# A change to a kernel

A Trainium2 kernel in raw Bass. Each change is traced through the code before it is run; then its result is given, and at the end why.

## The inputs

From the reference program:

~~~python
kernel_name = 'mk_recurrent_d2_jaxref_r4_d6d27f'
~~~

The reference program's inputs, by name, type and shape:

~~~text
L0_attn_x: float32 [4, 1024, 256]
L0_attn_proj_mat: float32 [16, 128]
L0_attn_wq: float32 [256, 256]
L0_attn_bq: float32 [256]
L0_attn_wk: float32 [256, 256]
L0_attn_bk: float32 [256]
L0_attn_wv: float32 [256, 256]
L0_attn_bv: float32 [256]
L0_attn_wo: float32 [256, 256]
L0_attn_bo: float32 [256]
L0_attn_ln1_g: float32 [256]
L0_attn_ln1_b: float32 [256]
L0_attn_w1: float32 [256, 1024]
L0_attn_b1: float32 [1024]
L0_attn_w2: float32 [1024, 256]
L0_attn_b2: float32 [256]
L0_attn_ln2_g: float32 [256]
L0_attn_ln2_b: float32 [256]
L0_ffn_W_r: float32 [256, 256]
L0_ffn_W_k: float32 [256, 256]
L0_ffn_W_v: float32 [256, 256]
L0_ffn_mu_r: float32 [256]
L0_ffn_mu_k: float32 [256]
L1_attn_W_in: float32 [1024, 256]
L1_attn_conv_w: float32 [512, 4]
L1_attn_conv_b: float32 [512]
L1_attn_W_xproj: float32 [48, 512]
L1_attn_W_dt: float32 [512, 16]
L1_attn_b_dt: float32 [512]
L1_attn_A_log: float32 [512, 16]
L1_attn_D_skip: float32 [512]
L1_attn_W_out: float32 [256, 512]
L1_ffn_gate_W: float32 [256, 8]
L1_ffn_gate_b: float32 [8]
L1_ffn_W1: float32 [8, 256, 512]
L1_ffn_b1: float32 [8, 512]
L1_ffn_W2: float32 [8, 512, 256]
L1_ffn_b2: float32 [8, 256]
L1_ffn_ln_gamma: float32 [256]
L1_ffn_ln_beta: float32 [256]
~~~

## The kernel

This version passes the check below. Parts that the changes do not touch are left out, as marked.

~~~python
import numpy as np
from contextlib import ExitStack
import concourse.bass as bass
from concourse import mybir
F32 = mybir.dt.float32
BF16 = mybir.dt.bfloat16
I32 = mybir.dt.int32
ALU = mybir.AluOpType
ACT = mybir.ActivationFunctionType
AX = mybir.AxisListType
B, L, D = 4, 1024, 256
P = 128
TB = L // P
NT = B * TB
KD = D // P
CH = 512
NC_ = L // CH
# ... lines 18 to 24 left out
E, HE = 8, 512
# ... lines 26 to 47 left out
def phase_a(nc, g):
# ... lines 49 to 53 left out
    ctx = ExitStack()
    with ctx:
        def sb(name, shape, dt=F32):
            return ctx.enter_context(nc.sbuf_tensor(name, shape, dt))
        def sem(name):
            return ctx.enter_context(nc.semaphore(name))
# ... lines 60 to 71 left out
        ident = sb("ident_a", [P, P])
# ... lines 73 to 86 left out
        x2T = sb("x2T", [P, KD, L])
        qkh = sb("qkh", [P, MF, CH])
# ... lines 89 to 96 stand in the diff
        xr = sb("xr", [P, KD, L])
        xk = sb("xk", [P, KD, L])
        kr = sb("kr", [P, KD, L])
        lgT = xr[0:E, 0, :]
        W = [ctx.enter_context(nc.psum_tensor(f"work{i}", [P, 2 * CH], F32)) for i in range(3)]
        kvp = ctx.enter_context(nc.psum_tensor("kvp", [P, CH], F32))
        atp = ctx.enter_context(nc.psum_tensor("atp", [P, CH], F32))
        sums = (kvp, atp)
        w_in = sem("w_in"); id_in = sem("ident_in"); c_in = sem("cols_in"); a_in = sem("attention_w_in"); p_in = sem("p_in")
# ... lines 106 to 112 stand in the diff
        tr_ok = sem("tr_ok"); hi_ok = sem("hi_ok"); r1_ok = sem("r1_ok"); mid_ok = sem("mid_ok"); lo_ok = sem("lo_ok")
        part_out = [sem(f"part_out{i}") for i in range(2)]; st_in = [sem(f"stack_in{i}") for i in range(2)]
        v_ok = sem("v_ok")
        turns_ok = sem("turns_ok"); rr_ok = sem("rr_ok"); ra_ok = sem("ra_ok")
        feat_ok = sem("feat_ok"); feat_used = sem("feat_used")
        kv_ok = sem("kv_ok"); kvs_ok = sem("kvs_ok"); kv_turned = sem("kv_turned"); at_ok = sem("at_ok")
        h_ok = sem("h_ok"); mix_ok = sem("mix_ok"); th_ok = sem("th_ok")
        kr_ok = sem("kr_ok"); kact_ok = sem("kact_ok"); out_ok = sem("out_ok"); g_ok = sem("g_ok")
        x1_ok = sem("x1_ok"); xnT_ok = sem("xnT_ok"); lg_ok = sem("lg_ok")
        READ = {}
# ... lines 123 to 153 left out
        with nc.Block() as block:
            @block.sync
            def _(sp):
                def load(dst, src, s=w_in):
                    sp.dma_start(dst, src).then_inc(s, 16)
                tokens = lambda ap: ap.rearrange("(t p) d -> p t d", p=P)
                matrix = lambda n: g[n].rearrange("(k p) n -> p k n", p=P)
                sp.dma_start(xin[:, :, :], tokens(g["x"][0])).then_inc(xin_in, 16)
                load(ident[:, :], g["ident"], id_in)
                with nc.allow_non_contiguous_dma(reason="vectors by channel, once"):
                    for i, n in enumerate(("bq", "bk", "ln1_g", "ln1_b", "ln2_g", "ln2_b", "mu_r", "mu_k")):
                        load(cols[:, i, :], g[n].rearrange("(k p) -> p k", p=P), c_in)
                for t, n in ((wk, "wk"), (wv, "wv"), (wq, "wq")):
                    load(t[:, :, :], matrix(n), a_in)
                for r in range(P // DH):
                    load(prj[DH * r:DH * r + DH, :], g["proj"], p_in)
                with nc.allow_non_contiguous_dma(reason="vectors by channel, once"):
                    load(b1c[:, :], g["b1"].rearrange("(k p) -> p k", p=P))
                    load(gateb[:, :], g["gate_b"].rearrange("(e a) -> e a", a=1))
                for i, n in enumerate(("bv", "bo", "b2")):
# ... lines 174 to 179 stand in the diff
                def parts_out(b, q):
                    sp.wait_ge(lo_ok, b * 4 + q + 1)
# ... lines 182 to 191 left out
                def batch(b, last):
                    for i in range(2):
                        sp.wait_ge(part_out[i], (b * 2 + 2) * 128)
                    sp.dma_start(xres[:, :, :], tokens(g["x"][b])).then_inc(xres_in, 16)
                    if not last:
                        sp.wait_ge(tr_ok, b * 6 + 4)
# ... lines 198 to 203 stand in the diff
                        parts_out(b + 1, 0)
                        parts_out(b + 1, 1)
# ... lines 206 to 208 left out
                    sp.dma_start(tokens(g["xn1_s"][b]), xh[:, :, :]).then_inc(stored, 16)
                    if not last:
                        parts_out(b + 1, 2)
                        parts_out(b + 1, 3)
                    sp.wait_ge(xnT_ok, b * NC_ + NC_)
                    sp.dma_start(g["xn1T_s"][b], kr[:, :, :]).then_inc(stored, 16)
# ... lines 215 to 217 left out
                unit_in(0, 1)
                parts_out(0, 2)
# ... lines 220 to 226 stand in the diff
                nc.gpsimd.memset(rnd[:, :], ROUND).then_inc(prep, 1)
                nc.gpsimd.memset(kv[:, :, :, :, :], 0.0).then_inc(prep, 1)
                nc.gpsimd.memset(xnT[:, :, 0:1], 0.0).then_inc(prep, 1)
                def low(b, q):
                    pool.wait_ge(mid_ok, b * 4 + q + 1)
                    nc.gpsimd.tensor_tensor(parts[:, q % 2, 2, :], fc[:, q % 3, :], parts[:, q % 2, 1, :], ALU.subtract).then_inc(lo_ok, 1)
                def add_bias(t, i, n, ok):
                    nc.gpsimd.tensor_tensor(t, t, bias[:, i:i + 1, :].to_broadcast([P, n, D]), ALU.add).then_inc(ok, 1)
# ... lines 235 to 244 left out
                pool.wait_ge(w_in, 16 * 12)
# ... lines 246 to 288 left out
            def _(dv):
                v_ = nc.vector
                def prepare():
# ... lines 292 to 296 left out
                    src = prj
                    for i in range(3):
                        v_.tensor_copy(prs[:, i, :], src[:, :]).then_inc(proj_split, 1)
                        if i < 2:
# ... lines 301 to 303 left out
                            src = prl
# ... lines 305 to 315 left out
                def mix(b, link, step):
                    i, k = divmod(step % (2 * KD), KD)
                    dst = (xr, xk)[i]
# ... lines 319 to 411 left out
                    v_.tensor_copy(g["lg"][:, bass.ds(b * TB, TB), :],
                                   slot(b, "gate")[:, 0:TB * E].rearrange("p (t e) -> p t e", t=TB)).then_inc(lg_ok, 1)
# ... lines 414 to 426 left out
            def _(ac):
                A = nc.scalar.activation
# ... lines 429 to 436 left out
                def before_features(b):
                    for i in range(4):
                        c = i % 2
                        if (i < 2) == (b > 0):
                            copy_transposed(b, "t", i, lambda k: x2T[:, k, c * CH:(c + 1) * CH], tr_ok,
                                            scale=lambda k: cols[:, 2, k:k + 1], bias=lambda k: cols[:, 3, k:k + 1])
# ... lines 443 to 478 left out
                def batch(b, last):
# ... lines 480 to 498 left out
                    for c in range(NC_):
                        copy_transposed(b, "xf", c, lambda k: x2T[:, k, c * CH:(c + 1) * CH], tr_ok,
                                        scale=lambda k: cols[:, 4, k:k + 1], bias=lambda k: cols[:, 5, k:k + 1])
# ... lines 502 to 523 left out
            def _(pe):
                mm = nc.tensor.matmul
# ... lines 526 to 711 left out
DI, NS, DC, DR = 512, 16, 4, 16
KI = DI // P
STEPS = KI * NS
NBB, NCB, NH, NU = 3, 4, 3, KI + 1
# ... lines 716 to 757 left out
def half_jobs():
# ... lines 759 to 761 left out
    for b in range(B):
        for i in range(STEPS):
            job = filler(b, *divmod(i, NS))
            if job and job[4] == PIECES[job[1]] - 1:
                at[job[:4]] = len(at)
# ... lines 767 to 772 stand in the diff
ND = E * D // P
def phase_me(nc, g):
    AT = half_jobs()
    with ExitStack() as ctx:
        def sb(name, shape, dt=F32):
# ... lines 778 to 784 stand in the diff
            n = int(np.prod(shape))
            v = of[:, at:at + n]
            v = v if dt is F32 else v.bitcast(dt)
            if len(shape) == 2:
                return v.rearrange("p (a b) -> p a b", b=shape[1])
            if len(shape) == 3:
                return v.rearrange("p (a b c) -> p a b c", b=shape[1], c=shape[2])
            return v
        w_in = part(early, 0, [KD, 2 * DI])
        xT = part(early, 2 * L, [KD, L])
        tapd = part(early, 4 * L, [KI, DC, P])
        sig = part(early, 6 * L, [2, L])
# ... lines 797 to 799 left out
        h = part(late, 0, [NH, L])
# ... lines 801 to 815 stand in the diff
        yT = sb("m_yT", [P, KI, L])
        bc = sb("m_bc", [2 * NS, L])
        dr = sb("m_dr", [2 * DR, L])
        so = sb("m_so", [P, TB, D])
        pos = sb("pos", [P, 2, NT], I32)
        ent = sb("ent", [P, 2, NT, 4], I32)
# ... lines 822 to 824 left out
        b1c = sb("e_b1c", [P, E * HE // P])
# ... lines 826 to 829 left out
        ones3 = sb("e_ones3", [3, P], BF16)
        taken = [0]
        def table(shape, dt=F32):
# ... lines 833 to 839 left out
        oh = table([NT, E]); tot = table([E, NT]); inc = table([E, NT]); a8 = table([NT, E]); cnt = table([4, E])
        jge = table([NTILE, E]); jf = table([NTILE]); posf = table([NT])
        tri = table([P]); ones = table([P]); ipad = table([NTILE, 4], I32)
# ... lines 843 to 845 left out
        def tile(shape):
# ... lines 847 to 849 left out
            return part(late, at, shape)
        rr = tile([NR, 2 * D]); out1 = tile([3, 2 * D]); mx = tile([4, 2 * D])
        b2 = u[:, :, :].rearrange("p m t -> p (m t)")[:, 0:E * D]
# ... lines 853 to 855 left out
        Q = [ctx.enter_context(nc.psum_tensor(f"m_Q{i}", [P, 2, CH], F32)) for i in range(4)]
        pT1, pM1, pM2, pT2 = Q
# ... lines 858 to 864 stand in the diff
        x_full = sem("m_x_full"); x_read = sem("m_x_read")
        sig_ok = sem("m_sig_ok"); silu_ok = sem("m_silu_ok"); soft_ok = sem("m_soft_ok"); dt_ok = sem("m_dt_ok"); du_ok = sem("m_du_ok")
        dA_ok = sem("m_dA_ok"); dB_ok = sem("m_dB_ok")
        h_ok = sem("m_h_ok"); pr_ok = sem("m_pr_ok"); y_full = sem("m_y_full"); yg_ok = sem("m_yg_ok")
        cst = sem("e_const"); rt = sem("e_route"); rt_pe = sem("e_route_pe"); rt_act = sem("e_route_act"); rt_ok = sem("e_route_ok")
        pads = sem("e_pads"); sc = sem("e_scattered"); ext_in = sem("e_ext_in"); bs = sem("e_bias_split"); b3_in = sem("e_bias_in")
        e_in = sem("e_small_in"); w1_in = sem("e_w1_in"); w2_in = sem("e_w2_in"); b2_in = sem("e_b2_in")
        r_in = [sem(f"e_row_in{i}") for i in range(NR)]; mx_in = [sem(f"e_mx_in{i}") for i in range(4)]
        t1 = sem("e_t1"); t1c = sem("e_t1c"); m1 = sem("e_m1"); m1c = sem("e_m1c")
        t2 = sem("e_t2"); t2c = sem("e_t2c"); m2 = sem("e_m2"); m2c = sem("e_m2c")
        row_ok = sem("e_row_ok"); r1_out = [sem(f"e_r1_out{i}") for i in range(3)]
        ln = sem("e_ln"); fn = sem("e_fn"); sl = sem("e_silu"); fin = sem("e_fin"); og_out = [sem(f"e_og_out{i}") for i in range(NF)]; f_out = sem("e_out")
        def tile_at(b, kind, m):
            return b * NQT + (TILES if b else TILES0).index((kind, m))
# ... lines 879 to 908 stand in the diff
                        sp.dma_start(g[f"ext{r}_s"].rearrange("(t p) w -> p t w", p=P), ipad).then_inc(pads, 16)
# ... lines 910 to 916 left out
                def next_input(b):
                    sp.wait_ge(x_full, AT[b - 1, "z", 3, 1] + 1)
                    sp.dma_start(xT[:, :, :], g["xn1T_s"][b]).then_inc(x_in, 16)
                def store_out(b):
                    sp.wait_ge(x_read, AT[b, "out", 0, 3] + 1)
                    sp.dma_start(g["mx_s"][b * L:(b + 1) * L, 0:D].rearrange("(t p) d -> p t d", p=P), so[:, :, :]).then_inc(stored, 16)
                def rows_in(b, i):
                    n = b * STEPS + i
                    row = lambda j: g["bc_s"][b, j:j + 1, :].to_broadcast([P, L])
                    if n >= NBB:
                        sp.wait_ge(dB_ok, n - NBB + 1)
                    sp.dma_start(bb[:, n % NBB, :], row(i % NS)).then_inc(b_in[n % NBB], 16)
# ... lines 929 to 966 left out
            def _(pool):
                nc.gpsimd.memset(xi[:, :, 0:DC - 1], 0.0).then_inc(prep, 1)
                nc.gpsimd.memset(dr[:, :], 1.0).then_inc(prep, 1)
# ... lines 970 to 972 left out
                nc.gpsimd.memset(ones[:, :], 1.0).then_inc(cst, 1)
# ... lines 974 to 976 left out
                nc.gpsimd.iota(eidx_i[:, :, :], pattern=[[0, NT], [1, E]], base=0, channel_multiplier=0).then_inc(cst, 1)
                nc.gpsimd.iota(jidx_i[:, :, :], pattern=[[1, NTILE], [0, E]], base=0, channel_multiplier=0).then_inc(cst, 1)
                for r in range(2):
                    for i in ((0, 1, 2), (1, 2))[r]:
                        nc.gpsimd.iota(ent[:, r, :, i], pattern=[[P, NT]], base=0, channel_multiplier=1).then_inc(cst, 1)
                pool.wait_ge(cst, 12)
                nc.gpsimd.memset(keep[:, :, 0:1], 0.0).then_inc(cst, 1)
                nc.gpsimd.affine_select(out=tri[:, :], in_=ones[:, :], compare_op=ALU.is_gt, fill=0.0, base=0,
                                        pattern=[[1, P]], channel_multiplier=-1).then_inc(cst, 1)
                def silu(b, kind, m):
                    q = tile_at(b, kind, m)
                    dst = (u if kind == "conv" else zs)[:, (b * KI + m) % NU, :]
                    pool.wait_ge(sig_ok, 3 * q + 3)
                    nc.gpsimd.tensor_tensor(dst, dst, sig[:, q % 2, :], ALU.mult).then_inc(silu_ok, 1)
# ... lines 991 to 996 stand in the diff
                    if n >= NH:
                        pool.wait_ge(y_full, n - NH + 1)
                    pool.wait_ge(h_ok, n + 1)
                    nc.gpsimd.tensor_tensor(pr[:, n % NH, :], h[:, n % NH, :], cb[:, n % NCB, :], ALU.mult).then_inc(pr_ok, 1)
# ... lines 1001 to 1033 left out
                        elif s == 13:
                            rate(t + 1)
# ... lines 1036 to 1041 stand in the diff
                    r, t = divmod(i, NT)
                    nc.gpsimd.indirect_dma_start(g[f"ext{r}_s"], bass.IndirectOffsetOnAxis(ap=pos[:, r, t:t + 1], axis=0),
                                                 ent[:, r, t, :], None).then_inc(sc, 16)
                for b in range(B):
                    for i in range(STEPS):
                        times_c(b, i)
# ... lines 1048 to 1055 stand in the diff
                    if n >= NR:
                        pool.wait_ge(t1, n - NR + 1)
# ... lines 1058 to 1062 left out
                pool.wait_ge(stored, 16 * B)
# ... lines 1064 to 1080 left out
                    if n >= 2 * LAG:
                        finished(n - 2 * LAG)
# ... lines 1083 to 1089 stand in the diff
                ac.wait_ge(a_ok, 2)
                def evacuate(b, kind, m, c):
# ... lines 1092 to 1094 left out
                    src = X[at % 2]
                    if kind == "x":
                        if m >= 2 or b:
                            ac.wait_ge(x_full, AT[b - (m < 2), "conv", (m - 2) % KI, 1] + 1)
# ... lines 1099 to 1106 stand in the diff
                            ac.wait_ge(yg_ok, t - NU + 1)
                        A(half(zs[:, t % NU, :], c), src[:, :], ACT.Identity).then_inc(x_read, 1)
                    elif kind == "bc":
                        if b:
                            ac.wait_ge(bc_st, 16 * b)
                        A(half(dr[0:DR, :], c), src[2 * NS:2 * NS + DR, :], ACT.Identity)
                        A(half(bc[:, :], c), src[0:2 * NS, :], ACT.Identity).then_inc(x_read, 1)
                    elif kind == "dt":
# ... lines 1115 to 1121 stand in the diff
                    else:
                        if b:
                            ac.wait_ge(stored, 16 * b)
                        A(so[:, 2 * c:2 * c + 2, :].rearrange("p t d -> p (t d)"), src[:, :], ACT.Identity).then_inc(x_read, 1)
                def sigmoid(b, kind, m, link):
                    q = tile_at(b, kind, m)
                    t = b * KI + m
                    v = sig[:, q % 2, :]
                    if link == 0:
                        ac.wait_ge(x_read, AT[b, kind, m, 1] + 1)
                        if q >= 2:
                            ac.wait_ge(silu_ok, q - 1)
                        A(v, (u if kind == "conv" else zs)[:, t % NU, :], ACT.Exp, scale=-1.0).then_inc(sig_ok, 1)
                    elif link == 1:
                        ac.wait_ge(sig_ok, 3 * q + 1)
                        A(v, v, ACT.Ln, bias=one[:, :]).then_inc(sig_ok, 1)
                    else:
                        ac.wait_ge(sig_ok, 3 * q + 2)
                        A(v, v, ACT.Exp, scale=-1.0).then_inc(sig_ok, 1)
                def softplus(t, link):
                    if link == 0:
                        ac.wait_ge(x_read, AT[t // KI, "dt", t % KI, 1] + 1)
                        A(soft[:, :], soft[:, :], ACT.Exp, scale=-1.0).then_inc(soft_ok, 1)
                    else:
                        ac.wait_ge(soft_ok, 2 * t + 1)
                        A(soft[:, :], soft[:, :], ACT.Ln, bias=one[:, :]).then_inc(soft_ok, 1)
                def decay(b, i):
                    n = b * STEPS + i
                    m = i // NS
                    ac.wait_ge(dt_ok, b * KI + m + 1)
# ... lines 1152 to 1157 stand in the diff
                        if s in (1, 2):
                            evacuate(0, "z", 0, s - 1)
# ... lines 1160 to 1265 left out
                A(ex[:, :, :], ex[:, :, :], ACT.Exp).then_inc(rt_act, 1)
                for kind, m, c in FIRST:
                    evacuate(0, kind, m, c)
                    if c and kind == "conv":
                        for link in range(3):
# ... lines 1271 to 1280 stand in the diff
                            block1(b, s)
# ... lines 1282 to 1288 left out
                ac.wait_ge(yg_ok, B * KI)
                ac.wait_ge(e_in, 64)
                def turned_in(r, n):
# ... lines 1292 to 1295 left out
                    A(xsT[:, q % 2, :], pT1[:, q % 2, 0:KD * P], ACT.Identity).then_inc(t1c, 1)
                def hidden(r, n):
# ... lines 1298 to 1301 left out
                    A(hs[:, q % 2, :], pM1[:, q % 2, :], ACT.Identity).then_inc(m1c, 1)
# ... lines 1303 to 1312 left out
                def silu(n):
                    ac.wait_ge(fn, n + 1)
                    A(f[:, n % NF, :], f[:, n % NF, :], ACT.Silu).then_inc(sl, 1)
# ... lines 1316 to 1330 left out
            def _(dv):
                v_ = nc.vector
                lg = g["lg"]
                v_.tensor_reduce(m8, lg[:, :, :], AX.X, ALU.max).then_inc(rt, 1)
# ... lines 1335 to 1346 stand in the diff
                    k[0] += 1
                    dv.wait_ge(rt, k[0])
                over_e = lambda ap, n: ap.unsqueeze(2).to_broadcast([P, n, E])
                over_t = lambda ap, n: ap.unsqueeze(1).to_broadcast([P, n, E])
                def route():
# ... lines 1352 to 1354 left out
                    step(v_.tensor_tensor(ex, ex, over_e(m8, NT), ALU.mult))
# ... lines 1356 to 1367 left out
                    for r in range(2):
# ... lines 1369 to 1375 left out
                        flat = lambda ap: ap.rearrange("p e t -> p (e t)")
# ... lines 1377 to 1390 left out
                        step(v_.tensor_scalar(jf, jf, float(E - 1), None, ALU.min))
                        step(v_.tensor_copy(texp[:, r, :], jf))
                    v_.memset(rs[:, 0, 0:1], 0.0).then_inc(rt_ok, 1)
                    dv.wait_ge(pads, 33)
                    dv.wait_ge(e_in, 64)
                    for i in range(3):
                        src = brs if i else brow
                        v_.tensor_copy(bsp[:, i, :], src[:, :]).then_inc(bs, 1)
                        if i < 2:
# ... lines 1400 to 1411 stand in the diff
                    dv.wait_ge(du_ok, t + 1)
                    if n >= 2:
                        dv.wait_ge(h_ok, n - 1)
                    v_.tensor_tensor(dB[:, n % 2, :], du[:, :], bb[:, n % NBB, :], ALU.mult).then_inc(dB_ok, 1)
                def scan(n):
                    dv.wait_ge(dA_ok, n + 1)
                    dv.wait_ge(dB_ok, n + 1)
                    if n >= NH:
                        dv.wait_ge(pr_ok, n - NH + 1)
                    v_.tensor_tensor_scan(h[:, n % NH, :], dA[:, :], dB[:, n % 2, :], 0.0, ALU.mult, ALU.add).then_inc(h_ok, 1)
                def gate(t):
                    dv.wait_ge(y_full, (t + 1) * NS)
                    dv.wait_ge(silu_ok, tile_at(t // KI, "z", t % KI) + 1)
                    if t >= KI:
# ... lines 1426 to 1438 stand in the diff
                gate(B * KI - 1)
                def boost(n):
# ... lines 1441 to 1446 left out
                    e = dv.value_load(texp[0:1, 0, n:n + 1], min_val=0, max_val=E - 1)
# ... lines 1448 to 1450 left out
                    v_.scalar_tensor_tensor(out1[:, n % 3, 0:D], m, 0.5, rr[:, n % NR, 0:D], ALU.mult, ALU.add).then_inc(row_ok, 1)
                    v_.scalar_tensor_tensor(m, m, w, rr[:, n % NR, 0:D], ALU.mult, ALU.add).then_inc(row_ok, 1)
# ... lines 1453 to 1457 left out
                def fuse(n):
# ... lines 1459 to 1462 left out
                    dst = f[:, n % NF, :]
# ... lines 1464 to 1467 left out
                def normalise(q):
# ... lines 1469 to 1476 left out
                    for i in range(GROUP):
                        dst = f[:, (q * GROUP + i) % NF, :]
# ... lines 1479 to 1481 left out
                    for i in range(GROUP):
                        dst = f[:, (q * GROUP + i) % NF, :]
                        v_.scalar_tensor_tensor(dst, dst, y[:, i:i + 1], gamma[:, 1, :], ALU.mult, ALU.add).then_inc(fn, 1)
                def finish(n):
                    dv.wait_ge(sl, n + 1)
                    dv.wait_ge(mx_in[n % 4], 16 * (n // 4) + 16)
                    dst = f[:, n % NF, :]
                    v_.tensor_tensor(dst, dst, mx[:, n % 4, 0:D], ALU.mult).then_inc(fin, 1)
                    dv.wait_ge(fin, 2 * n + 1)
                    v_.tensor_tensor(dst, dst, mx[:, n % 4, D:], ALU.add).then_inc(fin, 1)
# ... lines 1492 to 1500 left out
                    finish(n)
# ... lines 1502 to 1510 stand in the diff
                    dst = X[at % 2]
                    if piece == 0 and at >= 2:
                        pe.wait_ge(x_read, at - 1)
                    if kind in ("x", "z"):
                        pe.wait_ge(x_in, b * 16 + 16)
                        for k in range(KD):
                            ins = mm(dst[:, :], w_in[:, k, (m + KI * (kind == "z")) * P:(m + KI * (kind == "z") + 1) * P],
# ... lines 1518 to 1523 stand in the diff
                    elif kind == "bc":
                        pe.wait_ge(silu_ok, tile_at(b, "conv", 3) + 1)
                        for k in range(2 * piece, 2 * piece + 2):
                            ins = mm(dst[0:2 * NS + DR, :], w_bc[:, k, :], half(u[:, (b * KI + k) % NU, :], c),
                                     start=(k == 0), stop=(k == KI - 1), skip_group_check=True)
                    elif kind == "dt":
                        pe.wait_ge(x_read, AT[b, "bc", 0, c] + 1)
# ... lines 1531 to 1536 stand in the diff
                    if piece == PIECES[kind] - 1:
# ... lines 1538 to 1552 stand in the diff
                    ins.then_inc(y_full, 1)
                def count(r):
                    pe.wait_ge(cst, 14)
                    pe.wait_ge(rt, one_hot_at[r])
                    flat = oh.rearrange("p t e -> p (t e)")
                    mm(R0[:, 0:NT * E], tri[:, :], flat, start=True, stop=True).then_inc(rt_pe, 1)
                    mm(R1[:, 0:NT * E], ones[:, :], flat, start=True, stop=True).then_inc(rt_pe, 1)
                for kind, m, c in FIRST:
                    for piece in range(PIECES[kind]):
                        half_job(0, kind, m, c, piece)
                    if (kind, m, c) == ("x", 3, 1):
                        count(0)
                    elif (kind, m, c) == ("conv", 3, 1):
                        count(1)
                for b in range(B):
                    for i in range(STEPS):
                        n = b * STEPS + i
                        m, s = divmod(i, NS)
# ... lines 1571 to 1580 stand in the diff
                    for piece in range(2):
                        half_job(B - 1, "out", 0, c, piece)
# ... lines 1583 to 1592 left out
                def hidden(r, n):
                    q = r * NTILE + n
                    e = pe.value_load(texp[0:1, r, n:n + 1], min_val=0, max_val=E - 1)
                    if q == 0:
                        pe.wait_ge(w1_in, 16 * E)
# ... lines 1598 to 1611 left out
                def rows_out(r, n):
                    q = r * NTILE + n
                    e = pe.value_load(texp[0:1, r, n:n + 1], min_val=0, max_val=E - 1)
                    if q == 0:
                        pe.wait_ge(w2_in, 16 * E)
# ... lines 1617 to 1625 left out
                for r in range(2):
# ... lines 1627 to 1629 left out
                    for n in range(NTILE):
                        hidden_turned(r, n)
                        if n + 1 < NTILE:
                            hidden(r, n + 1)
# ... lines 1634 to 1645 stand in the diff
    [(n, "L0_attn_" + n, False) for n in ("bq", "bk", "ln1_g", "ln1_b", "ln2_g", "ln2_b", "b1", "bv", "bo", "b2",
                                          "wq", "wk", "wv", "wo", "w1", "w2", "x")]
# ... lines 1648 to 1650 left out
    + [(n, "L1_attn_" + n, False) for n in ("A_log", "conv_w", "conv_b", "b_dt", "D_skip")]
# ... lines 1652 to 1669 left out
~~~

## The check

Each version is built for the chip and then run in the instruction-level simulator with its race detector on. The run must end, and the outputs must be finite and agree with the reference within bounds. A version can fail by a data race, a semaphore race, a deadlock, NaN or inf, wrong values, a read of memory that it has not written, or a refusal by the build. The simulator fills memory that was never written with NaN and refuses most reads of bytes that still belong to an earlier tile. The race detector takes semaphore waits and drains, with what follows from them, as order. Queue order serves between TensorE's matmuls and transposes, except in the row-tile case below; on another engine it does not order a compute instruction's write after an earlier compute instruction's read, whatever the distance. It also counts as data races, when nothing orders them, two engines on one PSUM bank and 32-partition quadrant, reads included; two matmuls from different row tiles of one tiling mode into one bank and quadrant; and two Pool instructions in which different Q7 cores both read or both write the same 16 partitions, the cores being counted from each operand's start partition. A wait on an engine's compute instruction covers its earlier compute instructions. Most reads of SBUF or PSUM bytes last written under another tensor's name are refused, padding included.

## Change 1, to the kernel above

~~~diff
--- before.py
+++ after.py
@@ -89,8 +89,7 @@
         parts = qkh[:, 0:6, :].rearrange("p a t -> p (a t)").bitcast(BF16).rearrange("p (r s t) -> p r s t", r=2, s=3)
         stack = sb("stack", [P, 2, 4, L], BF16)
         v = sb("v", [P, TB, D])
-        fs = sb("fs", [P, 4, 2 * CH])
-        fc = sb("fc", [P, 4, 2 * CH])
+        fs, fc = (g["early"][:, i * 4 * L:i * 4 * L + 3 * L].rearrange("p (n t) -> p n t", t=L) for i in range(2))
         kvs = sb("kvs", [P, 2 * M])
         kv = sb("kv", [P, H // 2, 2, 2, 2 * DH])
         aT = sb("aT", [P, KD, L])
@@ -106,7 +105,7 @@
         vb_ok = sem("v_bias_ok"); xb_ok = sem("x_bias_ok"); sb_ok = sem("s_bias_ok")
         r_ok = sem("r_ok"); vv_ok = sem("vv_ok"); gl_ok = sem("gl_ok")
         proj_in = sem("proj_in"); proj_split = sem("proj_split"); prep = sem("prep")
-        xin_in = sem("xin_in"); xres_in = sem("xres_in"); stored = sem("stored")
+        xin_in = sem("xin_in"); xres_in = sem("xres_in"); stored = g["a_stored"]
         full = [sem(f"full{i}") for i in range(3)]
         dve = sem("dve_chain")
         xn_ok = sem("xn_ok"); x2_ok = sem("x2_ok"); xh_ok = sem("xh_ok"); s1_ok = sem("s1_ok")
@@ -174,6 +173,7 @@
                     load(bias[:, i, :], g[n].rearrange("(a n) -> a n", a=1).to_broadcast([P, D]))
                 for t, n in ((wo, "wo"), (wr, "W_rT"), (wkk, "W_kT"), (wvv, "W_vT"), (w1, "w1"), (w2, "w2"), (gate_w, "gate_W")):
                     load(t[:, :, :], matrix(n))
+                scan_weights(nc, g, sp)
                 sp.wait_ge(proj_split, 7)
                 for i, (p, n) in enumerate(STACK):
                     sp.dma_start(projS[p:p + n, :], prs[p:p + n, i, :]).then_inc(proj_in, 16)
@@ -198,6 +198,10 @@
                         sp.dma_start(xin[:, :, :], tokens(g["x"][b + 1])).then_inc(xin_in, 16)
                     for u in range(2, 8):
                         unit_in(b, u)
+                    if last:
+                        sp.wait_ge(feat_used, B * 32)
+                        sp.wait_ge(stored, 48 * B)
+                        first_input(g, sp)
                     sp.wait_ge(x1_ok, b + 1)
                     sp.dma_start(tokens(g["mx_s"][bass.ds(b * L, L), D:2 * D]), s1[:, :, :]).then_inc(stored, 16)
                     if not last:
@@ -220,7 +224,6 @@
                 parts_out(0, 3)
                 for b in range(B):
                     batch(b, b == B - 1)
-                sp.wait_ge(stored, 48 * B + 48)
             @block.gpsimd
             def _(pool):
                 nc.gpsimd.memset(halfpi[:, :], float(np.float32(np.pi / 2))).then_inc(prep, 1)
@@ -767,6 +770,8 @@
     for c in range(4):
         at[B - 1, "out", 0, c] = len(at)
     return at
+DRIVE = (10, 13, 13, 14)
+SKIP = 2
 NTILE = 39
 GROUP = 3
 NR, NF, LAG = 6, 9, 6
@@ -778,7 +783,7 @@
             return ctx.enter_context(nc.sbuf_tensor(name, shape, dt))
         def sem(name):
             return ctx.enter_context(nc.semaphore(name))
-        early = sb("early", [P, 4 * 2 * L])
+        early = g["early"]
         rows = sb("rows", [P, 4 * 2 * L])
         late = sb("late", [P, 10 * L])
         def part(of, at, shape, dt=F32):
@@ -801,15 +806,9 @@
         pr = part(late, 3 * L, [NH, L])
         dB = part(late, 6 * L, [2, L])
         dt = part(late, 8 * L, [2, L])
-        w_bc = sb("mw_bc", [P, KI, 2 * NS + DR])
-        w_dt = sb("mw_dt", [DR + 1, DI])
+        w_bc, w_dt, acol, taps, vecs, one, ident = (g[n] for n in ("w_bc", "w_dt", "acol", "taps", "vecs", "one", "ident_m"))
         w_out = sb("mw_out", [P, KI, D])
-        acol = sb("acol", [P, KI, NS])
-        taps = sb("taps", [P, KI, DC])
-        vecs = sb("vecs", [P, 2, KI])
-        one = sb("one", [P, 1])
-        ident = sb("ident_m", [P, P])
-        skipd = sb("skipd", [P, KI, P])
+        dus = sb("dus", [P, L])
         xi = sb("m_xi", [P, 2, DC - 1 + L])
         zs = sb("m_zs", [P, NU, L])
         u = sb("m_u", [P, NU, L])
@@ -858,7 +857,8 @@
         dA, du, _, Y = (q[:, :, :].rearrange("p a b -> p (a b)") for q in Q)
         X = [Q[2][:, i, :] for i in range(2)]
         R0, R1 = Q[3][:, 0, :], Q[3][:, 1, :]
-        w_ok = sem("m_w_in"); prep = sem("m_prep"); diag_ok = sem("m_diag"); a_ok = sem("m_a_ok"); x_in = sem("m_x_in")
+        w_ok, in_ok, x_in, a_stored = (g[n] for n in ("m_w_in", "m_in_ok", "m_x_in", "a_stored"))
+        wo_in = sem("m_wo_in"); skip_ok = sem("m_skip_ok"); dus_ok = sem("m_dus_ok"); prep = sem("m_prep"); diag_ok = sem("m_diag"); a_ok = sem("m_a_ok")
         bc_st = sem("m_bc_stored"); stored = sem("m_stored")
         b_in = [sem(f"m_b_in{i}") for i in range(NBB)]
         c_in = [sem(f"m_c_in{i}") for i in range(NCB)]
@@ -879,30 +879,16 @@
         half = lambda ap, c: ap[:, c * CH:(c + 1) * CH]
         turns_of = [len(range(i, NTILE, NR)) for i in range(NR)]
         one_hot_at = []
-        LOADS = 12
         with nc.Block() as block:
             @block.sync
             def _(sp):
-                def load(dst, src):
-                    sp.dma_start(dst, src).then_inc(w_ok, 16)
-                sp.dma_start(xT[:, :, :], g["xn1T_s"][0]).then_inc(x_in, 16)
-                load(w_in[:, :, :], g["W_inT"].rearrange("(k p) n -> p k n", p=P))
+                sp.dma_start(w_out[:, :, :], g["W_outT"].rearrange("(k p) n -> p k n", p=P)).then_inc(wo_in, 16)
                 with nc.allow_non_contiguous_dma(reason="small weights, once"):
-                    load(w_bc[:, :, 0:2 * NS], g["W_xprojT"][:, DR:].rearrange("(k p) n -> p k n", p=P))
-                    load(w_bc[:, :, 2 * NS:], g["W_xprojT"][:, 0:DR].rearrange("(k p) n -> p k n", p=P))
-                    load(w_dt[0:DR, :], g["W_dtT"])
-                    load(w_dt[DR:DR + 1, :], g["b_dt"].rearrange("(a n) -> a n", a=1))
-                    load(w_out[:, :, :], g["W_outT"].rearrange("(k p) n -> p k n", p=P))
-                    load(acol[:, :, :], g["A_log"].rearrange("(k p) n -> p k n", p=P))
-                    load(taps[:, :, :], g["conv_w"].rearrange("(k p) n -> p k n", p=P))
-                    for i, n in enumerate(("conv_b", "D_skip")):
-                        load(vecs[:, i, :], g[n].rearrange("(k p) -> p k", p=P))
-                    load(ident[:, :], g["ident"])
-                    load(one[:, :], g["ident"][0:1, 0:1].to_broadcast([P, 1]))
                     sp.dma_start(brow[:, :], g["e_b2"].rearrange("e n -> (e n)").rearrange("(p n) -> p n", p=P)).then_inc(e_in, 16)
                     sp.dma_start(b1c[:, :], g["e_b1"].rearrange("e (k p) -> p (e k)", p=P)).then_inc(e_in, 16)
                 for i, n in enumerate(("ln_gamma", "ln_beta")):
                     sp.dma_start(gamma[:, i, :], g[n].rearrange("(a n) -> a n", a=1).to_broadcast([P, D])).then_inc(e_in, 16)
+                sp.wait_ge(a_stored, 48 * B + 48)
                 sp.wait_ge(pads, 1)
                 with nc.allow_non_contiguous_dma(reason="16 bytes a row"):
                     for r in range(2):
@@ -991,6 +977,12 @@
                 def rate(t):
                     pool.wait_ge(soft_ok, 2 * t + 2)
                     nc.gpsimd.tensor_tensor(dt[:, t % 2, :], dt[:, t % 2, :], soft[:, :], ALU.add).then_inc(dt_ok, 1)
+                def drive(t):
+                    pool.wait_ge(dt_ok, t + 1)
+                    pool.wait_ge(silu_ok, tile_at(t // KI, "conv", t % KI) + 1)
+                    if t:
+                        pool.wait_ge(du_ok, t)
+                    nc.gpsimd.tensor_tensor(dus[:, :], dt[:, t % 2, :], u[:, t % NU, :], ALU.mult).then_inc(dus_ok, 1)
                 def times_c(b, i):
                     n = b * STEPS + i
                     pool.wait_ge(c_in[n % NCB], 16 * (n // NCB) + 16)
@@ -1036,6 +1028,7 @@
                 for m in range(KI):
                     silu(0, "conv", m)
                 rate(0)
+                drive(0)
                 pool.wait_ge(rt_ok, 1)
                 pool.wait_ge(pads, 33)
                 def enter(i):
@@ -1048,8 +1041,12 @@
                         if b in (1, 2) and i % 2:
                             enter(((b - 1) * STEPS + i) // 2)
                         besides(b, i // NS, i % NS)
+                        t = b * KI + i // NS
+                        if i % NS == DRIVE[i // NS] and t + 1 < B * KI:
+                            drive(t + 1)
                 pool.wait_ge(yg_ok, B * KI)
                 pool.wait_ge(ext_in, 32)
+                pool.wait_ge(a_stored, 48 * B + 48)
                 def index(r, n, i):
                     return bass.IndirectOffsetOnAxis(ap=ext[:, r, n, i:i + 1], axis=0)
                 for n in range(NTILE):
@@ -1083,7 +1080,7 @@
             @block.scalar
             def _(ac):
                 A = nc.scalar.activation
-                ac.wait_ge(w_ok, 16 * LOADS)
+                ac.wait_ge(w_ok, 16 * g["loads"])
                 ac.wait_ge(prep, 2)
                 nc.scalar.preload_act_table_set("natural_log_exp_and_others")
                 A(acol[:, :, :], acol[:, :, :], ACT.Exp).then_inc(a_ok, 1)
@@ -1099,8 +1096,8 @@
                         A(xi[:, m % 2, DC - 1 + c * CH:DC - 1 + (c + 1) * CH], src[:, :], ACT.Identity).then_inc(x_read, 1)
                     elif kind == "conv":
                         if t >= NU:
-                            ac.wait_ge(y_full, (t - NU) * NS + 1)
-                            ac.wait_ge(du_ok, t - NU + 1)
+                            ac.wait_ge(skip_ok, t - NU + 1)
+                            ac.wait_ge(dus_ok, t - NU + 1)
                         A(half(u[:, t % NU, :], c), src[:, :], ACT.Identity, bias=vecs[:, 0, m:m + 1]).then_inc(x_read, 1)
                     elif kind == "z":
                         if t >= NU:
@@ -1115,7 +1112,7 @@
                         if t:
                             ac.wait_ge(dt_ok, t)
                         if t >= 2:
-                            ac.wait_ge(du_ok, t - 1)
+                            ac.wait_ge(dus_ok, t - 1)
                             ac.wait_ge(dA_ok, (t - 1) * NS)
                         A(half(dt[:, t % 2, :], c), src[:, :], ACT.Relu)
                         A(half(soft[:, :], c), src[:, :], ACT.Abs).then_inc(x_read, 1)
@@ -1152,6 +1149,17 @@
                     if n:
                         ac.wait_ge(h_ok, n)
                     A(dA[:, :], dt[:, (b * KI + m) % 2, :], ACT.Exp, scale=acol[:, m, i % NS:i % NS + 1]).then_inc(dA_ok, 1)
+                def drive_out(t):
+                    ac.wait_ge(dus_ok, t + 1)
+                    if t:
+                        ac.wait_ge(dB_ok, t * NS)
+                    A(du[:, :], dus[:, :], ACT.Identity).then_inc(du_ok, 1)
+                def skip_term(t):
+                    if t:
+                        ac.wait_ge(yg_ok, t)
+                    else:
+                        ac.wait_ge(rt_ok, 1)
+                    A(Y[:, :], u[:, t % NU, :], ACT.Identity, scale=vecs[:, 1, t % KI:t % KI + 1]).then_inc(skip_ok, 1)
                 def block0(b, s):
                     t = b * KI
                     if b == 0:
@@ -1271,10 +1279,15 @@
                             sigmoid(0, kind, m, link)
                 for link in range(2):
                     softplus(0, link)
+                drive_out(0)
                 for b in range(B):
                     for i in range(STEPS):
                         decay(b, i)
                         m, s = divmod(i, NS)
+                        if s == NS - 1 and b * KI + m + 1 < B * KI:
+                            drive_out(b * KI + m + 1)
+                        if s == SKIP:
+                            skip_term(b * KI + m)
                         if m == 0:
                             block0(b, s)
                         elif m == 1:
@@ -1335,12 +1348,12 @@
                 dv.wait_ge(rt, 1)
                 v_.tensor_tensor(ex, lg[:, :, :], m8.unsqueeze(2).to_broadcast([P, NT, E]), ALU.subtract).then_inc(rt, 1)
                 dv.wait_ge(rt, 2)
-                dv.wait_ge(a_ok, 1)
-                v_.tensor_scalar(acol[:, :, :], acol[:, :, :], -1.0, None, ALU.mult).then_inc(a_ok, 1)
+                dv.wait_ge(w_ok, 16 * g["loads"])
                 for m in range(KI):
                     for k in range(DC):
                         v_.tensor_scalar(tapd[:, m, k, :], ident[:, :], taps[:, m, k:k + 1], None, ALU.mult).then_inc(diag_ok, 1)
-                    v_.tensor_scalar(skipd[:, m, :], ident[:, :], vecs[:, 1, m:m + 1], None, ALU.mult).then_inc(diag_ok, 1)
+                dv.wait_ge(a_ok, 1)
+                v_.tensor_scalar(acol[:, :, :], acol[:, :, :], -1.0, None, ALU.mult).then_inc(a_ok, 1)
                 k = [2]
                 def step(ins):
                     ins.then_inc(rt, 1)
@@ -1400,12 +1413,6 @@
                             dv.wait_ge(bs, 2 * i + 1)
                             v_.tensor_tensor(brs[:, :], src[:, :], bsp[:, i, :], ALU.subtract).then_inc(bs, 1)
                             dv.wait_ge(bs, 2 * i + 2)
-                def drive(t):
-                    dv.wait_ge(dt_ok, t + 1)
-                    dv.wait_ge(silu_ok, tile_at(t // KI, "conv", t % KI) + 1)
-                    if t:
-                        dv.wait_ge(dB_ok, t * NS)
-                    v_.tensor_tensor(du[:, :], dt[:, t % 2, :], u[:, t % NU, :], ALU.mult).then_inc(du_ok, 1)
                 def times_b(n):
                     t = n // NS
                     dv.wait_ge(b_in[n % NBB], 16 * (n // NBB) + 16)
@@ -1426,13 +1433,10 @@
                         dv.wait_ge(x_full, AT[t // KI - 1, "out", 0, 3] + 1)
                     v_.tensor_tensor(yT[:, t % KI, :], zs[:, t % NU, :], Y[:, :], ALU.mult).then_inc(yg_ok, 1)
                 route()
-                drive(0)
                 times_b(0)
                 for n in range(B * STEPS):
                     scan(n)
                     if n + 1 < B * STEPS:
-                        if (n + 1) % NS == 0:
-                            drive((n + 1) // NS)
                         times_b(n + 1)
                     if n >= NS and n % NS == 1:
                         gate(n // NS - 1)
@@ -1502,9 +1506,8 @@
             @block.tensor
             def _(pe):
                 mm = nc.tensor.matmul
-                pe.wait_ge(w_ok, 16 * LOADS)
-                pe.wait_ge(prep, 2)
-                pe.wait_ge(diag_ok, KI * (DC + 1))
+                pe.wait_ge(w_ok, 16 * g["loads"])
+                pe.wait_ge(in_ok, 16)
                 done = [0]
                 def half_job(b, kind, m, c, piece=0):
                     at = AT[b, kind, m, c]
@@ -1518,6 +1521,8 @@
                                      half(xT[:, k, :], c), start=(k == 0), stop=(k == KD - 1))
                     elif kind == "conv":
                         pe.wait_ge(x_read, AT[b, "x", m, c] + 1)
+                        if b == 0:
+                            pe.wait_ge(diag_ok, (m + 1) * DC)
                         for k in range(2 * piece, 2 * piece + 2):
                             ins = mm(dst[:, :], tapd[:, m, k, :], xi[:, m % 2, c * CH + k:c * CH + k + CH],
                                      start=(k == 0), stop=(k == DC - 1), skip_group_check=True)
@@ -1531,6 +1536,8 @@
                         ins = mm(dst[:, :], w_dt[:, m * P:(m + 1) * P], half(dr[0:DR + 1, :], c), start=True, stop=True)
                     else:
                         pe.wait_ge(yg_ok, b * KI + KI)
+                        if b == 0:
+                            pe.wait_ge(wo_in, 16)
                         for k in range(KI):
                             ins = mm(dst[:, piece * D:(piece + 1) * D], yT[:, k, (2 * c + piece) * P:(2 * c + piece + 1) * P], w_out[:, k, :],
                                      start=(k == 0), stop=(k == KI - 1), skip_group_check=True)
@@ -1538,15 +1545,10 @@
                         assert at == done[0]
                         done[0] += 1
                         ins.then_inc(x_full, 1)
-                def skip_term(t):
-                    if t:
-                        pe.wait_ge(yg_ok, t)
-                    else:
-                        pe.wait_ge(rt_ok, 1)
-                    for c in range(NC_):
-                        mm(half(Y, c), skipd[:, t % KI, :], half(u[:, t % NU, :], c), start=True, stop=False, skip_group_check=True)
                 def add_state(n):
                     pe.wait_ge(pr_ok, n + 1)
+                    if n % NS == 0:
+                        pe.wait_ge(skip_ok, n // NS + 1)
                     for c in range(NC_):
                         ins = mm(half(Y, c), ident[:, :], half(pr[:, n % NH, :], c),
                                  start=False, stop=(n % NS == NS - 1), skip_group_check=True)
@@ -1571,10 +1573,10 @@
                         job = filler(b, m, s)
                         if job:
                             half_job(*job)
-                        if s == 2:
-                            skip_term(n // NS)
+                        if s == 3:
+                            add_state(n - 3)
                             add_state(n - 2)
-                        if n and s != 1:
+                        if n and s not in (1, 2):
                             add_state(n - 1)
                 add_state(B * STEPS - 1)
                 for c in range(4):
@@ -1634,12 +1636,31 @@
                         if n + 2 < NTILE:
                             turned_in(r, n + 2)
                         rows_out(r, n)
+def scan_weights(nc, g, sp):
+    matrix = lambda ap: ap.rearrange("(k p) n -> p k n", p=P)
+    with nc.allow_non_contiguous_dma(reason="small weights, once"):
+        pairs = [(g["w_bc"][:, :, 0:2 * NS], matrix(g["W_xprojT"][:, DR:])), (g["w_bc"][:, :, 2 * NS:], matrix(g["W_xprojT"][:, 0:DR])),
+                 (g["w_dt"][0:DR, :], g["W_dtT"]), (g["w_dt"][DR:DR + 1, :], g["b_dt"].rearrange("(a n) -> a n", a=1)),
+                 (g["acol"][:, :, :], matrix(g["A_log"])), (g["taps"][:, :, :], matrix(g["conv_w"])),
+                 (g["vecs"][:, 0, :], g["conv_b"].rearrange("(k p) -> p k", p=P)), (g["vecs"][:, 1, :], g["D_skip"].rearrange("(k p) -> p k", p=P)),
+                 (g["ident_m"][:, :], g["ident"]), (g["one"][:, :], g["ident"][0:1, 0:1].to_broadcast([P, 1]))]
+        for dst, src in pairs:
+            sp.dma_start(dst, src).then_inc(g["m_w_in"], 16)
+    g["loads"] = len(pairs)
+def first_input(g, sp):
+    e = g["early"]
+    sp.dma_start(e[:, 0:2 * L].rearrange("p (k n) -> p k n", k=KD), g["W_inT"].rearrange("(k p) n -> p k n", p=P)).then_inc(g["m_in_ok"], 16)
+    sp.dma_start(e[:, 2 * L:4 * L].rearrange("p (k n) -> p k n", k=KD), g["xn1T_s"][0]).then_inc(g["m_x_in"], 16)
 def blocks(nc, g):
     for name, shape, dt in (("xn1_s", [B, L, D], F32), ("xn1T_s", [B, P, KD, L], F32), ("mx_s", [B * L, 2 * D], F32), ("bc_s", [B, 2 * NS, L], F32),
                             ("ext0_s", [NTILE * P, 4], I32), ("ext1_s", [NTILE * P, 4], I32), ("r1_s", [NTILE * P, 2 * D], F32), ("st_s", [4, 8, 3, DH, L], BF16), ("og_s", [B * L + NTILE * P, D], F32)):
         g[name] = nc.dram_tensor(name, shape, dt).ap()
-    with nc.sbuf_tensor("lg", [P, NT, E], F32) as lg:
-        g["lg"] = lg
+    with ExitStack() as ctx:
+        for name, shape in (("early", [P, 8 * L]), ("lg", [P, NT, E]), ("w_bc", [P, KI, 2 * NS + DR]), ("w_dt", [DR + 1, DI]), ("acol", [P, KI, NS]),
+                            ("taps", [P, KI, DC]), ("vecs", [P, 2, KI]), ("one", [P, 1]), ("ident_m", [P, P])):
+            g[name] = ctx.enter_context(nc.sbuf_tensor(name, shape, F32))
+        for name in ("m_w_in", "m_in_ok", "m_x_in", "a_stored"):
+            g[name] = ctx.enter_context(nc.semaphore(name))
         phase_a(nc, g)
         phase_me(nc, g)
 INPUTS = (
~~~

### Trace

1. Hunks, mostly in diff order.
 - `fs`, `fc`: from own `[P,4,1024]` tensors to three-slot views of `early`, bytes 0..3L and 4L..7L in fp32 elements.
 - `stored` becomes `g["a_stored"]`, shared by both phases.
 - SP: `scan_weights` added. In the last batch come waits on `feat_used` 128 and `stored` 192, then `first_input`. The wait for 240 that closed phase A is removed.
 - `DRIVE`, `SKIP` constants. `early`, small weights and `ident` move to the outer scope. `skipd` is gone; `dus` `[P,L]` is added.
 - Semaphores `wo_in`, `skip_ok`, `dus_ok` are new; `m_w_in`, `m_in_ok`, `m_x_in` are shared.
 - SP of the second phase loads `w_out`, biases and gamma, then waits `a_stored` 240.
 - Pool: `drive` writes `dus`. ACT: `drive_out` writes `du` (PSUM `Q[1]`) and `skip_term` writes `Y` (PSUM `Q[3]`).
 - ACT: guards of `u` and `dt` change.
 - DVE: `skipd` and `drive` are removed; `tapd` goes before the `acol` negation.
 - PE: waits reworked, `skip_term` removed, `add_state` reordered around s = 1..3.

2. Does `early` match its second-phase views? `w_in` is KD*2*DI = 2048 = 2L elements at 0, `xT` is 2L at 2L, `tapd` is 4*4*128 = 2L at 4L. `first_input` writes `e[:, 0:2 * L]` and `e[:, 2 * L:4 * L]`, the same ranges, under the same tensor name. Three slots fit `fc[:, q % 3, :]`. Other slot indices are in lines left out.

3. Does `sp.wait_ge(stored, 48 * B)` deadlock? Three stores a batch are printed: 192 in all. The passing code waited for 240, so 48 more come from left-out lines. Without the last batch's three stores the total is 240 - 48 = 192, which equals the new threshold. The mx store that follows in the last batch is not needed to reach it, provided the extra 48 come earlier. `xn1T_s[0]` has then landed before `first_input` reads it. `feat_used` counting is left out.

4. With the final wait gone, the last `s1`, `xh` and `kr` stores may still be reading SBUF when phase ME begins. ME writes `w_out`, `dr`, `xi`, `ent` before anything printed waits on `a_stored`, whereas `cb` and `bb` are filled by SP after the wait. Do those early writes overlap `s1`, `xh` or `kr`? The sizes before `x2T` are left out, so the addresses cannot be formed. A race is possible here but not shown.

5. Weights: ten loads give `m_w_in` 160, and ACT, DVE and PE wait `16 * g["loads"]` = 160. `tapd` for m is guarded by `pe.wait_ge(diag_ok, (m + 1) * DC)`: 4, 8, 12, 16 out of 16. PE lost `prep` 2, but the conv read of `xi` waits `x_read` from ACT, which itself waited `prep` 2. `w_out` is guarded by `wo_in` 16. The `acol` negation follows `a_ok` 1, and ACT proceeds at 2.

6. `drive` on Pool: SBUF operands only. `dus` is rewritten after `du_ok` t, and its inputs are ordered by `dt_ok` and `silu_ok`. `drive_out(t)` writes `du` after `dB_ok` t*16, so DVE has finished its reads for tile t-1; `times_b` waits `du_ok` t+1. For n = 15, ACT waits `dB_ok` 16, which `times_b(15)` supplies after scan 14, so there is no cycle there. Whether each `rate(t+1)` precedes `drive(t+1)` on Pool depends partly on left-out lines.

7. `u` reuse: for t = 5, ACT waits `skip_ok` 1 and `dus_ok` 1. The PE `bc` reads of batch 0 precede the conv job whose `x_full` ACT waits on, so dropping the `y_full` wait leaves those reads ordered. `dt` reuse waits `dus_ok` t-1 and `dA_ok`, covering tile t-2.

8. `add_state` order: at s = 0 state 16t-1 is added; at s = 1 and 2 none; at s = 3 states 16t, 16t+1, 16t+2. Each state appears once. Pool's `times_c(16t+3)` waits `y_full` 16t+1, which PE gives at s = 3. ACT's `skip_term(t)` waits `yg_ok` t, and gate(t-1) needs state 16t-1, added at PE s = 0. `add_state(16t)` waits `skip_ok` t+1, so accesses to `Y` by ACT, PE and DVE are ordered.

9. Does the accumulation still add to the skip term? Formerly PE wrote it with `start=True, stop=False` over each whole 512-column half. Now `A(Y[:, :], u[:, t % NU, :], ...)` seeds PSUM from ScalarE, and every matmul there has `start=False`. The Trainium skill's page on PSUM says that ScalarE and VectorE writes neither set nor clear `has_written`, and that a matmul without `first_mm` overwrites where the bit is clear. So the bits left in `Q[3]` by the last PE work decide.

10. That work is `count`: `mm(R0[:, 0:NT * E], tri[:, :], flat, start=True, stop=True)` and the same for `R1`. NT = 4*8 = 32 and E = 8, so 256 columns are written. `R0` and `R1` are the two banks of `Q[3]`, 512 fp32 columns each. By the same page, `first_mm` clears the bits of the whole 2 KiB bank over the written quadrants, and the matmul then sets only its columns. After `count(0)` and `count(1)`, columns 0..255 of each bank are set and 256..511 clear, whatever phase A left.

11. Can anything set the rest before the first state? The printed `FIRST` jobs and fillers write `X`, in `Q[2]`; nothing printed between `count(1)` and `add_state(0)` writes `Q[3]` from PE. ACT `skip_term(0)` runs after `rt_ok` 1 and sets no bit. `add_state(0)` then adds in columns 0..255 but overwrites columns 256..511 of both halves.

12. For b = 0, m = 0, tokens 256..511 and 768..1023 therefore lose D_skip*u on all 128 channels. States 1..15 add normally since the bits are now set. In tile 1 and later all bits are set and no `start=True` touches `Q[3]` until after the scan, so those seeds survive. The loss is confined to one tile, but covers half of batch 0's tokens and a quarter of its inner channels, and passes through `gate` into `yT`, `w_out` and `mx_s`. All values remain finite.

13. Ranking: the lost skip term is certain on every schedule and follows from printed lines. The in-flight store of step 4 would be met earlier if addresses overlap, but that cannot be established. The Pool order of step 6 and the `feat_used` count are open on left-out lines only. The forecast is finite wrong values, from the ScalarE seed of `Y` being overwritten where `count` left the written bits clear.

Verdict before the run: it gives wrong values (chance of passing: 7 in 100).

### Result

The version failed with a data race.

~~~text
RaceCondition: Single-core race (core 0)
WRITE(e_ones3) without proper synchronization with prior op READ(kr) that updates a_stored to 240, but this WRITE only waited on a_stored >= 192. The prior op is SDMA packets on HWDGE queue of SP (qSPDynamicHW) engines 0,1,2,3,4,5,6,7,8,9,10,11,12,13,14,15 (#290 on engine 0).
Prior Instruction I-412 :  SP DMACopy wait:S[xnT_ok]>=8 out=[dt.float32@xn1T_s_set+786432:[[2048, 128], [1, 2048]]] in=[dt.float32@kr_set:[[2048, 128], [1, 2048]]] queue=qSPDynamicHW mode=Copy oob_is_err=True cce_op=AluOpType.bypass single_packet=False ant_dge_precooked=True  update:S[a_stored]+=16
Current Instruction I-7599 :  PL Memset out=[dt.bfloat16@e_ones3_set:[[128, 3], [1, 128]]] mode=Const constant=16256  update:S[e_const]++1
~~~

## Trying a fix

Step 4: Pool's `e_ones3` memset overlaps `kr`, still read by the store that brings `a_stored` to 240; the phase boundary carries only SP's 192. The phase-end wait must return, covering every writer. Steps 9 to 12 hold too: `Y` needs all its written bits set.

~~~diff
--- before.py
+++ after.py
@@ -225,4 +225,5 @@
                 for b in range(B):
                     batch(b, b == B - 1)
+                sp.wait_ge(stored, 48 * B + 48)
             @block.gpsimd
             def _(pool):
@@ -860,5 +861,5 @@
         w_ok, in_ok, x_in, a_stored = (g[n] for n in ("m_w_in", "m_in_ok", "m_x_in", "a_stored"))
         wo_in = sem("m_wo_in"); skip_ok = sem("m_skip_ok"); dus_ok = sem("m_dus_ok"); prep = sem("m_prep"); diag_ok = sem("m_diag"); a_ok = sem("m_a_ok")
-        bc_st = sem("m_bc_stored"); stored = sem("m_stored")
+        bc_st = sem("m_bc_stored"); stored = sem("m_stored"); y_open = sem("m_y_open")
         b_in = [sem(f"m_b_in{i}") for i in range(NBB)]
         c_in = [sem(f"m_c_in{i}") for i in range(NCB)]
@@ -1159,5 +1160,5 @@
                         ac.wait_ge(yg_ok, t)
                     else:
-                        ac.wait_ge(rt_ok, 1)
+                        ac.wait_ge(y_open, 1)
                     A(Y[:, :], u[:, t % NU, :], ACT.Identity, scale=vecs[:, 1, t % KI:t % KI + 1]).then_inc(skip_ok, 1)
                 def block0(b, s):
@@ -1567,4 +1568,8 @@
                     elif (kind, m, c) == ("conv", 3, 1):
                         count(1)
+                pe.wait_ge(rt_ok, 1)
+                for c in range(NC_):
+                    ins = mm(half(Y, c), ident[:, :], half(u[:, 0, :], c), start=True, stop=True, skip_group_check=True)
+                ins.then_inc(y_open, 1)
                 for b in range(B):
                     for i in range(STEPS):
~~~

The restored wait puts all of the first phase's stores before any second-phase write, while the early weight and input loads stay. Two full-width matmuls after `rt_ok` set every written bit of `Y` before ScalarE seeds it; `y_open` orders them. `rt_ok` needs no later TensorE work on printed lines, so a deadlock is unlikely. The main risks are hidden faults in left-out lines, such as Pool's `rate` against `drive`, and how the simulator treats a seeded accumulation. Chance of passing: 70 in 100.

The patched version passed the check.

The run confirms that the two repairs together pass; it tested neither alone, so the loss of the skip term remains argued rather than run, and nothing was run on a chip. The restored wait cures the race. It is not the only cure, as "must return" suggests: a wait for the full 240 before each early write over freed bytes would order them too. The restored wait gives up the overlap of the last stores with the second phase's start, and leaves both later waits on `a_stored` redundant. The opening matmuls hold TensorE's scan loop until `rt_ok`.

## Why change 1 failed

The rule that decides the case is the message's together with the Trainium skill's DMA page: only the full completion count shows that a transfer is done. A lower count on the same semaphore says nothing of the stores still in flight. SP passes its wait for 192 before it issues the last batch's three stores, so that count cannot cover them. Before the change, the wait for 240 that closed the first phase put them before every write of the second. The new waits for 240 stand after SP's first loads and after Pool's scan, too late for an early memset. A chip could be harmed: the skill's overview calls unsynchronised access a real hazard, and an early memset would put foreign bytes into `xn1T_s` (not run).

The trace in hindsight. Step 4 reached the place, but closed with "A race is possible here but not shown", as if exact addresses were needed. Printed sizes were enough to weigh it: `rows` 32, `late` 40, `zs` and `u` 20 each, `yT` 16, `so` and `xi` about 8 each, and `w_out`, `dus`, `bc`, `dr` 4 each make about 160 KiB a partition, plus 32 for `early`, of roughly 208 usable. Little of the first phase's freed space stays unused, `kr` is its last printed `sb`, and `ones3` is declared late in the second phase. Overlap with an early write was likely. Step 13 therefore ranked the race too low.

Steps 9 to 12 name a second fault that the message does not test. The patched version lacks it: two matmuls over the full 512 columns of each bank set every written bit before ScalarE seeds `Y`.

To carry over. When a change removes the wait that ends a phase whose SBUF tensors are then freed, check each early write of the next phase against the stores still in flight. If the two phases nearly fill SBUF, treat overlap as likely even where exact addresses cannot be formed.
